# A change to a kernel

A Trainium2 kernel in raw Bass. Each change is traced through the code before it is run; then its result is given, and at the end why.

## The inputs

The reference program's inputs, by name, type and shape:

~~~text
L0_attn_x: float32 [4, 512, 128]
L0_attn_W_dq: float32 [64, 128]
L0_attn_W_uq: float32 [128, 64]
L0_attn_W_dkv: float32 [64, 128]
L0_attn_W_uk: float32 [128, 64]
L0_attn_W_uv: float32 [128, 64]
L0_attn_W_o: float32 [128, 128]
L0_ffn_router_w: float32 [128, 8]
L0_ffn_w0_kernel: float32 [8, 128, 688]
L0_ffn_w1_kernel: float32 [8, 128, 688]
L0_ffn_wo_kernel: float32 [8, 688, 128]
L1_attn_Wq: float32 [128, 128]
L1_attn_Wk: float32 [128, 128]
L1_attn_Wv: float32 [128, 128]
L1_attn_Wo: float32 [128, 128]
L1_attn_bo: float32 [128]
L1_ffn_Wr1: float32 [128, 32]
L1_ffn_br1: float32 [32]
L1_ffn_Wr2: float32 [32, 8]
L1_ffn_br2: float32 [8]
L1_ffn_Ws1: float32 [128, 512]
L1_ffn_bs1: float32 [512]
L1_ffn_Ws2: float32 [512, 128]
L1_ffn_bs2: float32 [128]
L1_ffn_We1: float32 [8, 128, 512]
L1_ffn_be1: float32 [8, 512]
L1_ffn_We2: float32 [8, 512, 128]
L1_ffn_be2: float32 [8, 128]
~~~

## The kernel

This version passes the check below. Parts that the changes do not touch are left out, as marked.

~~~python
from contextlib import ExitStack
import concourse.bass as bass
from concourse import mybir
F32 = mybir.dt.float32
F32R = mybir.dt.float32r
BF16 = mybir.dt.bfloat16
ALU = mybir.AluOpType
ACT = mybir.ActivationFunctionType
AX = mybir.AxisListType.X
P = 128
BATCH, SEQ, C = 4, 512, 128
TOK = BATCH * SEQ
TILES = TOK // P
QT = SEQ // P
BLOCKS = TOK // 512
EPS = 1e-5
G, E = 8, 8
GTOK = TOK // G
CAP = (int(2.0 * GTOK / E) + 3) // 4 * 4
# ... lines 20 to 23 left out
SLOTS = E * CAP
# ... lines 25 to 27 left out
HID1 = 512
ICH = HID1 // P
E1 = E + 1
# ... lines 31 to 36 left out
HD = C // NH
# ... lines 38 to 46 left out
MAX_SECOND = {0: 1, 2: 4, 4: 7, 7: 11}
WEIGH = [(kt, q, q + (SEQ - P * kt) // 2) for kt in range(QT) for q in (P * kt, P * kt + (SEQ - P * kt) // 2)][:5]
# ... lines 49 to 57 stand in the diff
    CONST_AT[_name] = (CONST_N, CONST_N + _n)
    CONST_N += _n
def constants():
    import numpy as np
    t = np.zeros((P, CONST_N), np.float32)
    def part(name):
# ... lines 64 to 81 left out
class Chain:
    def __init__(self, eng, sem):
        self.eng, self.sem, self.n, self.i, self.per = eng, sem, 0, None, 0
    def step(self, ins):
        self.need(self.mark(ins))
    def mark(self, ins):
        ins.then_inc(self.sem, 1)
        self.n += 1
        return self.n
    def need(self, n):
        self.eng.wait_ge(self.sem, n if self.i is None else self.i * self.per + n)
# ... lines 93 to 98 left out
def program(nc, a, const, out):
    ctx = ExitStack()
    with ctx:
        where = {}
        def sb(name, shape, dt=F32):
            where[name] = -(-nc.sbuf_base // 32) * 32
            return ctx.enter_context(nc.sbuf_tensor(name, shape, dt))
        def over(name, under, skip, shape, dt):
            return nc.alloc_sbuf_tensor_at(name, shape, dt, offset=where[under] + skip)
        def sem(name):
            return ctx.enter_context(nc.semaphore(name))
# ... lines 110 to 125 stand in the diff
        X = sb("X", [P, TILES, C])
        normed = sb("normed", [P, 2 * TOK])
        XN = normed[:, 0:TOK].rearrange("p (t c) -> p t c", t=TILES)
        XT = normed[:, TOK:2 * TOK]
        XTH = over("xt_high", "normed", 4 * TOK, [P, TOK], F32R)
        XTL = over("xt_low", "normed", 0, [P, TOK], F32R)
        stats = sb("stats", [P, TILES, 6])
        mv = sb("mv", [P, TILES, 2])
        std = sb("std", [P, TILES])
        rstd = sb("rstd", [P, TILES])
# ... lines 136 to 162 left out
        wr1_l = sb("wr1_l", [P, RH], F32R)
# ... lines 164 to 167 left out
        u1 = sb("u1", [P, E1, HID1])
        d1 = sb("d1", [P, E1, ICH, C])
        u1l = over("u1_low", "u1", 0, [P, E1, HID1], F32R)
        d1l = over("d1_low", "d1", 0, [P, E1, ICH, C], F32R)
        u1h = over("u1_high", "aarena", 0, [P, E1, HID1], F32R)
        d1h = over("d1_high", "warena", 0, [P, E1, ICH, C], F32R)
# ... lines 174 to 186 left out
        part, total = eo_f[:, TOK:TOK + 512], eo_f[:, TOK + 512:TOK + 1024]
        wT = eo_f[0:VW, TOK + 1024:TOK + 1024 + TOK // 2].bitcast(BF16)
        awk, at = {}, 0
        for n, rows, cols in (("dq", KVL, C), ("uq", C, KVL), ("dkv", KVL, C), ("uk", C, KVL), ("uv", C, KVL),
                              ("o", C, C), ("q1", C, C), ("k1", C, C), ("v1", C, C), ("o1", C, C),
                              ("uqT", KVL, C), ("woT0", C, C), ("mqT", C, C), ("keffT", KVL, C), ("veff", KVL, C), ("be1_rows", E1 * ICH, P), ("be2_rows", E1, C)):
# ... lines 193 to 214 left out
        o_T = sb("o_T", [P, 4 * P])
        o_rows = ei_f[:, TOK:2 * TOK].rearrange("p (t c) -> p t c", t=TILES)
# ... lines 217 to 222 left out
        heads_d = nc.dram_tensor("heads_d", (BATCH, NH, SEQ, HD), F32).ap()
        orec = sb("orec", [P, 16])
        otmp = sb("otmp", [P, 16, HD])
        prepared = [(uqT, KVL, C), (woT0, C, C), (wq_rep[:, :, 0:3, :], C, C), (mqT, C, C), (keffT, KVL, C), (veff, KVL, C),
                    (wk_rep[:, :, 0:3, :], C, C), (wv[:, :], C, C)] + \
                   [(wqkv[:, C * n:C * n + C], C, C) for n in range(3)] + \
                   [(woT1[:, :], C, C), (be1c[:, :, :].rearrange("p e c -> p (e c)"), P, E1 * ICH), (be2c[:, :], P, E1)]
# ... lines 230 to 237 stand in the diff
        split_h, split_l = sem("split_h"), sem("split_l")
        F0 = ("logits shifted ex m1 p1 m1c p2 gates disp disp_ps ei w_up0 w_up1 up gelu hid down eo cmb "
              "eot_ps eot ct_ps ct out x")
        F1 = ("ones_row h1_ps h1 logits shifted ex dlt e2 wpad wt_ps wt wb_ps wb up silu hi rest_s rest down shared "
              "wout sum out x")
        AT = ("v_ps v va a_full a_hi a_free qk mx_ps mx nm_hi nm nm_dma st exp pv os heads")
        MX = "qkv_ps qkv prod max sub ex pv_free pv o o_out rows ot_ps ot out_ps x"
        PH = [sems("f0a", F0), sems("at0", AT), sems("f0b", F0),
              sems("f1a", F1), sems("at1", MX), sems("f1b", F1)]
        for half, s in enumerate(PH):
# ... lines 248 to 252 left out
        def head_products(u, slot, q0, q1):
            n = q1 - q0
            q4 = qk_t[:, slot, 0:C].rearrange("p (q d) -> p q d", q=NH)[:, q0:q1, :].unsqueeze(2).to_broadcast([P, n, NH, HD])
# ... lines 256 to 266 stand in the diff
                for part in range(2):
                    eng.dma_start(qs[j][MROW + part:MROW + part + 97:32, :].bitcast(F32), nm[:, part, :].bitcast(F32))\
                       .then_inc(s["nm_dma"], 16)
        @block.sync
        def _(sp):
# ... lines 272 to 278 stand in the diff
                sp.dma_start(w0_s[n], a["L0_ffn_w0_kernel"][e, :, :].rearrange("e m h -> m (e h)"))\
                  .then_inc(s[f"w_up{n}"], 16)
                sp.dma_start(w1_s[n], a["L0_ffn_w1_kernel"][e, :, :].rearrange("e m h -> m (e h)"))\
# ... lines 282 to 285 left out
                sp.dma_start(wo_s[n][0:HSZ[-1], HCH - 1, :], wo[HP * (HCH - 1):HID0, :]).then_inc(s[f"w_up{n}"], 16)
            def experts(s):
                for n in range(2):
                    load_expert(s, n, n)
                with sp.Fori(0, E // 2 - 1) as i:
                    for n in range(2):
                        sp.wait_ge(s["down"], 2 * i + n + 1)
# ... lines 293 to 298 left out
            def mixing(s):
                with sp.Fori(0, BATCH) as i:
                    for n in range(4):
                        sp.wait_ge(s["o"], 4 * i + n + 1)
# ... lines 303 to 305 left out
                    sp.wait_ge(s["o_out"], 64 * i + 64)
                    rows = heads_d[bass.ds(i, 1), :, :, :].rearrange("b h s d -> (b h s d)")
# ... lines 308 to 313 stand in the diff
            mixing(PH[4])
            for q in range(4):
                sp.wait_ge(PH[5]["x"], q + 1)
                sp.dma_start(out.rearrange("b (t p) c -> p (b t) c", p=P)[:, 4 * q:4 * q + 4, :],
                             X[:, 4 * q:4 * q + 4, :]).then_inc(x_out, 16)
            sp.wait_ge(x_out, 64)
        @block.gpsimd
        def _(pool):
# ... lines 322 to 326 left out
            pool.memset(wpad[:, :, :], 0.0).then_inc(zeros_up, 1)
            def combine_rows(s):
                pool.wait_ge(s["gates"], 1)
                for t in range(TILES):
# ... lines 331 to 336 left out
                    pool.tensor_tensor(cmb[:, t % 4, :], cmb_tmp[:, 0, :], cmb_tmp[:, 1, :], ALU.add).then_inc(s["cmb"], 1)
# ... lines 338 to 373 left out
                def step(u, j, first=False, last=False):
                    if not last:
                        products(u + 1, (j + 1) % 4)
                    if not first:
                        weigh(u - 1, (j + 3) % 4)
                    less_max(u, j)
# ... lines 380 to 392 left out
            def split_weights():
                for n in range(SPLITS):
                    full, hi, lo = expert_weights(n)
                    pool.wait_ge(split_h, n + 1)
                    pool.tensor_tensor(lo, full, hi.bitcast(F32), ALU.subtract).then_inc(split_l, 1)
                pool.wait_ge(split_l, SPLITS)
            def mixture1(s):
                bias_row(s)
                for k in range(BLOCKS * ICH):
                    pool.wait_ge(s["silu"], k + 1)
                    pool.tensor_tensor(hid_l[:, k % RING, :], hid_f[:, k % RING, :],
                                       hid_h[:, k % RING, :].bitcast(F32), ALU.subtract).then_inc(s["rest_s"], 1)
                def add(i, e):
# ... lines 406 to 410 left out
                    pool.tensor_tensor(total if e == E - 1 else part, part, wout[:, e % 2, :], ALU.add).then_inc(s["sum"], 1)
# ... lines 412 to 418 left out
            combine_rows(PH[2])
            split_weights()
            mixture1(PH[3])
            mixing(PH[4])
# ... lines 423 to 428 stand in the diff
                act.dma_start(awk[n], a[name]).then_inc(aw_in, 16)
            act.dma_start(bo_r[:, :], a["L1_attn_bo"].rearrange("(o c) -> o c", o=1)).then_inc(aw_in, 16)
            f1 = "L1_ffn_"
            act.dma_start(be1_rows[0:E * ICH, :], a[f1 + "be1"].rearrange("e (c p) -> (e c) p", p=P)).then_inc(aw_in, 16)
            act.dma_start(be1_rows[E * ICH:E1 * ICH, :], a[f1 + "bs1"].rearrange("(c p) -> c p", p=P)).then_inc(aw_in, 16)
            act.dma_start(be2_rows[0:E, :], a[f1 + "be2"]).then_inc(aw_in, 16)
            act.dma_start(be2_rows[E:E + 1, :], a[f1 + "bs2"].rearrange("(o c) -> o c", o=1)).then_inc(aw_in, 16)
            act.dma_start(wr1[:, :], a[f1 + "Wr1"]).then_inc(f1_in, 16)
# ... lines 437 to 457 stand in the diff
                dst, rows, cols = prepared[k]
                act.wait_ge(prep_ps, k + 1)
                src = B[k % 2][0:rows, 0:cols]
                if k in repeated:
                    src = src.rearrange("p (h d) -> p h d", h=NH).unsqueeze(2).to_broadcast([P, NH, 3, HD])
                act.activation(dst, src, ACT.Copy).then_inc(prep_sb, 1)
            def mixture0(s, first):
# ... lines 465 to 467 left out
                if first:
                    act.wait_ge(zeros_up, 1)
                for g in range(G):
                    act.wait_ge(s["disp_ps"], g + 1)
                    act.activation(ei[:, :, g, :], B[5 + g % 2].rearrange("p (e c) -> p e c", e=E), ACT.Copy)\
                       .then_inc(s["ei"], 1)
                    if first:
# ... lines 475 to 480 stand in the diff
                            m = HSZ[c]
                            k = 2 * HCH * i + HCH * n + c
                            act.wait_ge(s["up"], k + 1)
# ... lines 484 to 486 left out
                        act.wait_ge(s["down"], 2 * i + n + 1)
                        act.activation(eo[:, :, bass.ds(2 * i + n, 1), :].rearrange("p g e c -> p g (e c)"),
                                       B[4].rearrange("p (g c) -> p g c", g=G), ACT.Copy).then_inc(s["eo"], 1)
                for g in range(G):
# ... lines 491 to 498 stand in the diff
                    act.wait_ge(s["h1_ps"], q + 1)
# ... lines 500 to 503 left out
                def hidden(k, ring, e, c, high):
                    act.wait_ge(s["up"], k + 1)
# ... lines 506 to 513 left out
                for q in range(BLOCKS):
                    act.wait_ge(s["wt_ps"], q + 1)
                    act.activation(wT[:, 512 * q:512 * q + 512], B[q % 2][0:VW, :], ACT.Copy).then_inc(s["wt"], 1)
                def expert(i, e):
                    for c in range(ICH):
                        hidden(BLOCKS * ICH + E * ICH * i + ICH * e + c, (ICH * e + c) % RING, e, c, c + 1 < ICH)
                        if c == 1:
                            act.wait_ge(s["wb_ps"], E * i + e + 1)
                            if not (isinstance(i, int) and i == 0 and e < 2):
                                act.wait_ge(s["wout"], E * i + e - 1)
# ... lines 524 to 532 stand in the diff
                    act.wait_ge(s["a_full"], n + 1)
                    if isinstance(n, int) and 2 <= n < 6:
# ... lines 535 to 541 left out
                def step(u, j, base, do):
                    n = base
                    for x in range(8):
                        kt, rp = x // 2, x % 2
                        q0 = P * kt
                        act.wait_ge(s["st"], 8 * u + x + 1)
                        act.activation(pt[:, kt, 2 * rp:2 * rp + 2, q0:SEQ], pairs[1 + rp][:, :, q0:SEQ],
                                       ACT.Exp, scale=SCALE).then_inc(s["exp"], 1)
                        if x in (0, 4) and "a" in do:
                            hi(n, x // 4)
                            n += 1
                        if x == 1 and "o" in do:
                            act.wait_ge(s["pv"], u)
                            act.activation(osb, B[7], ACT.Copy).then_inc(s["os"], 1)
                        if x == 2 and "m" in do:
                            max_hi(n, u + 1, (j + 1) % 4)
                            n += 1
# ... lines 559 to 561 left out
                for q in range(4):
                    act.wait_ge(s["v_ps"], q + 1)
                    act.activation(vtok[:, 4 * q:4 * q + 4, :].rearrange("p t c -> p (t c)"), B[2 + q], ACT.Copy)\
                       .then_inc(s["v"], 1)
                step(0, 0, 7, "am")
                with act.Fori(0, 3) as i:
# ... lines 568 to 577 stand in the diff
                    act.wait_ge(s["qkv_ps"], u + 1)
                    if not (isinstance(u, int) and u < 4):
# ... lines 580 to 582 left out
                    act.activation(vT_t[:, j, :, :].rearrange("p d h -> p h d"),
                                   B[2 + j % 2][:, 2 * C:3 * C].rearrange("p (h d) -> p h d", h=NH), ACT.Copy)\
                       .then_inc(s["qkv"], 1)
                def exponentials(u, j):
                    act.wait_ge(s["sub"], u + 1)
                    act.activation(pr_t[:, j, :, :], sc_t[:, j, :, :], ACT.Exp, scale=SCALE).then_inc(s["ex"], 1)
                def turned(b):
                    act.wait_ge(s["ot_ps"], b + 1)
                    act.activation(o_T[:, :], B[0], ACT.Copy).then_inc(s["ot"], 1)
                for u in range(2):
                    evacuate(u, u)
                for u in range(4):
                    evacuate(u + 2, (u + 2) % 4)
                    exponentials(u, u)
                with act.Fori(0, BATCH - 2) as i:
# ... lines 598 to 600 left out
                    turned(i)
                for u in range(12, TILES):
# ... lines 603 to 610 stand in the diff
            mixture1(PH[3])
            mixing(PH[4])
            mixture1(PH[5])
        @block.vector
        def _(dve):
            ch = Chain(dve, vec_self)
            def bc(col, n=E):
                return col.unsqueeze(2).to_broadcast([P, TILES, n])
# ... lines 619 to 649 stand in the diff
                ch.step(dve.tensor_reduce(top[:, :], lps, AX, ALU.max))
                dve.tensor_tensor(lg[:, :, :], lps, bc(top[:, :]), ALU.subtract).then_inc(s["shifted"], 1)
# ... lines 652 to 663 left out
            def slots(ps, one_hot, slot):
                ch.step(dve.tensor_tensor(tmp8[:, :, :], ps, bce(SLOT0), ALU.add))
# ... lines 666 to 673 stand in the diff
                first_max(raw, gate1, m1)
                ch.step(dve.scalar_tensor_tensor(rest[:, :, :], m1[:, :, :], 0.5, raw[:, :, :], ALU.is_lt, ALU.mult))
# ... lines 676 to 696 left out
                with dve.Fori(0, E // 2) as i:
                    for n in range(2):
                        for c in range(HCH):
# ... lines 700 to 703 left out
                            if c in TURN:
                                k = TURN.index(c)
                                dve.wait_ge(s["ct_ps"], 4 * i + 2 * n + k + 1)
                                dve.tensor_copy(wide[:, bass.ds(4 * i + 2 * n + k, 1), :].rearrange("p t s -> p (t s)"),
# ... lines 708 to 713 stand in the diff
                ins = dve.scalar_tensor_tensor(xq, ps, 0.5, xq, ALU.mult, ALU.add)
                ins.then_inc(s["x"], 1)
                dve.wait_ge(s["x"], q + 1)
            def mixture1(s):
# ... lines 718 to 722 left out
                dve.tensor_tensor(e2t[:, :], gate2[:, :], gate1[:, :], ALU.subtract).then_inc(s["dlt"], 1)
# ... lines 724 to 735 left out
                for i in range(BLOCKS):
                    dve.wait_ge(s["down"], i + 1)
                    dve.tensor_scalar(shared[:, 512 * i:512 * i + 512], B[SHARED_BANK[i]], be2c[:, E:E1], None, ALU.add)\
                       .then_inc(s["shared"], 1)
                def low(i, e, c):
                    k = (ICH * e + c) % RING
                    dve.wait_ge(s["silu"], BLOCKS * ICH + E * ICH * i + ICH * e + c + 1)
# ... lines 743 to 746 left out
                def high(i, e):
                    k = (ICH * e + ICH - 1) % RING
                    dve.wait_ge(s["silu"], BLOCKS * ICH + E * ICH * i + ICH * (e + 1))
                    dve.tensor_copy(hid_h[:, k, :], hid_f[:, k, :]).then_inc(s["hi"], 1)
                def weigh(i, e):
                    dve.wait_ge(s["down"], BLOCKS + E * i + e + 1)
# ... lines 753 to 755 left out
                    dve.scalar_tensor_tensor(wout[:, e % 2, :], B[6 + e % 2], be2c[:, e:e + 1], wb[:, e % 2, :],
                                             ALU.add, ALU.mult).then_inc(s["wout"], 1)
# ... lines 758 to 762 left out
                def add_out(i):
                    dve.wait_ge(s["out"], i + 1)
                    xq = X[:, bass.ds(4 * i, 4), :].rearrange("p t c -> p (t c)")
                    dve.scalar_tensor_tensor(xq, B[5], 0.5, xq, ALU.mult, ALU.add).then_inc(s["x"], 1)
                def block(i, first=False, last=False):
                    for e in range(E):
# ... lines 769 to 775 left out
                        if more:
# ... lines 777 to 782 stand in the diff
                low(0, 0, ICH - 1)
                block(0, first=True)
                with dve.Fori(1, BLOCKS - 1) as i:
# ... lines 786 to 794 stand in the diff
                    dst, lo = ((qs, Q_LO), (ks, K_LO))[k]
                    dve.scalar_tensor_tensor(dst[j], qk_hi[:, k, :].bitcast(F32), lo, B[projected(n)], ALU.mult, ALU.add)\
                       .then_inc(s["a_free"], 1)
                def max_lo(n, u, j):
                    dve.wait_ge(s["nm_hi"], u + 1)
                    dve.scalar_tensor_tensor(nm[:, 1, :], B[6][0:4, :], -1.0, nm[:, 0, :].bitcast(F32),
                                             ALU.mult, ALU.subtract).then_inc(s["nm"], 1)
# ... lines 802 to 811 left out
                def heads_out(n, u):
                    dve.wait_ge(s["a_full"], n + 1)
                    if not (isinstance(u, int) and u == 0):
                        dve.wait_ge(s["heads"], u)
# ... lines 816 to 819 left out
                def heads_add(n, u, b, j):
                    dve.wait_ge(s["a_free"], n + 1)
                    o4 = otmp[:, :, :].rearrange("p (t r) d -> p t (r d)", r=4)
                    cols = slice(4 * HD * j, 4 * HD * (j + 1))
                    xs = X[:, bass.ds(4 * b, 4), cols]
                    dve.tensor_tensor(xs, xs, o4, ALU.add).then_inc(s["heads"], 1)
                def step(u, b, j, base, do):
                    n = base
                    for x in range(8):
                        if "b" in do:
                            maxima(u + 2, (j + 2) % 4, MAX_FIRST[x])
                        if x == 7 and "o" in do:
                            heads_add(n - 1, u - 1, b if j else b - 1, (j + 3) % 4)
                        if x in (1, 5) and "a" in do:
                            split(n, u + 3, (j + 3) % 4, x // 4)
                            n += 1
                        if x == 3 and "m" in do:
                            max_lo(n, u + 1, (j + 1) % 4)
                            n += 1
                        if x == 6 and "o" in do:
                            heads_out(n, u - 1)
                            n += 1
                        if "b" in do and x in MAX_SECOND:
                            maxima(u + 2, (j + 2) % 4, MAX_SECOND[x])
# ... lines 844 to 854 left out
                with dve.Fori(0, 3) as i:
                    ch.loop(i, 4)
# ... lines 857 to 870 stand in the diff
                    dve.tensor_reduce(pvs[:, j % 2, :, :], p4, AX, ALU.add).then_inc(s["pv_free"], 1)
# ... lines 872 to 876 left out
                def step(u, j, score=True, total=True, out=True):
                    summed = ch.n
                    if score:
                        dve.wait_ge(s["qkv"], u + 1)
                        made = ch.mark(dve.tensor_tensor(*head_products(u, j, 0, NH - POOL_HEADS), ALU.mult))
                    if out:
                        ch.need(summed)
                        inverse = ch.mark(dve.reciprocal(hrec[:, (j + 2) % 4, :], hsum[:, (j + 2) % 4, :]))
                        outputs(u - 2, (j + 2) % 4)
                    if score:
                        ch.need(made)
                        dve.wait_ge(s["prod"], u + 1)
                        p4 = prod[:, j % 2, :].rearrange("p (q k d) -> p q k d", q=NH, k=NH)
                        reduced = ch.mark(dve.tensor_reduce(sc_t[:, j, :, :], p4, AX, ALU.add))
                    if out:
                        ch.need(inverse)
                        divide(u - 2, (j + 2) % 4)
                    if score:
                        ch.need(reduced)
                        dve.tensor_reduce(hmax[:, j, :], sc_t[:, j, :, :], AX, ALU.max).then_inc(s["max"], 1)
                    if total:
                        dve.wait_ge(s["ex"], u)
                        ch.mark(dve.tensor_reduce(hsum[:, (j + 3) % 4, :], pr_t[:, (j + 3) % 4, :, :], AX, ALU.add))
                def add_out(b):
                    dve.wait_ge(s["out_ps"], b + 1)
                    xq = X[:, bass.ds(4 * b, 4), :].rearrange("p t c -> p (t c)")
                    dve.tensor_tensor(xq, B[1], xq, ALU.add).then_inc(s["x"], 1)
                step(0, 0, total=False, out=False)
                step(1, 1, out=False)
                step(2, 2)
                step(3, 3)
                with dve.Fori(0, BATCH - 2) as i:
                    ch.loop(i, 16)
                    for n in range(4):
# ... lines 911 to 923 stand in the diff
            mixture0(PH[2], False)
            mixture1(PH[3])
            mixing(PH[4])
# ... lines 927 to 933 stand in the diff
                     (2, uqT, w["dq"]),
# ... lines 935 to 940 left out
            def give(k):
                need, lhsT, rhs = gives[k]
                _, rows, cols = prepared[k]
# ... lines 944 to 951 left out
            def norm(s):
                for t in range(TILES):
                    pe.wait_ge(ln["xn"], TILES * s["half"] + t + 1)
                    if t % 4 == 0 and t >= 8:
                        pe.wait_ge(ln["xt"], BLOCKS * s["half"] + t // 4 - 1)
                        if s["split"] is not None:
                            pe.wait_ge(ln["xl"], BLOCKS * s["split"] + t // 4 - 1)
                    ins = pe.transpose(B[(t // 4) % 2][:, P * (t % 4):P * (t % 4) + P], XN[:, t, :], IDENT)
                    if t % 4 == 3:
                        ins.then_inc(ln["xt_ps"], 1)
            def xt_tile(t):
                return XT[:, P * t:P * t + P]
            def mixture0(s, first):
# ... lines 965 to 1002 left out
                with pe.Fori(0, E // 2) as i:
                    for n in range(2):
                        pe.wait_ge(s[f"w_up{n}"], 64 * i + 64)
                        xin = ei[:, bass.ds(2 * i + n, 1), :, :].rearrange("p e g c -> p (e g c)")
                        def down(c):
# ... lines 1008 to 1032 left out
                pe.wait_ge(s["ct"], TILES)
# ... lines 1034 to 1052 left out
            def mixture1(s):
                norm(s)
                def parts(out, wh, wl, xh, xl, start=True, stop=True):
                    pe.matmul(out, wh, xh, start=start, stop=False)
                    pe.matmul(out, wh, xl, start=False, stop=False)
                    return pe.matmul(out, wl, xh, start=False, stop=stop)
                pe.wait_ge(split_l, 1)
                for q in range(BLOCKS):
                    pe.wait_ge(ln["xt"], BLOCKS * s["half"] + q + 1)
                    pe.wait_ge(ln["xl"], BLOCKS * s["split"] + q + 1)
                    if q >= 2:
                        pe.wait_ge(s["h1"], q - 1)
                    cols = slice(512 * q, 512 * q + 512)
                    parts(B[4 + q % 2][0:RH, :], wr1_h[:, :], wr1_l[:, :], XTH[:, cols], XTL[:, cols]).then_inc(s["h1_ps"], 1)
                pe.wait_ge(s["ones_row"], 1)
                pe.wait_ge(s["h1"], BLOCKS)
# ... lines 1069 to 1071 left out
                def up(k, block, e, c):
                    if not (isinstance(k, int) and k < ICH):
                        pe.wait_ge(s["silu"], k - ICH + 1)
                    cols = bass.ds(512 * block, 512)
                    h = slice(P * c, P * c + P)
                    parts(B[c], u1h[:, e, h], u1l[:, e, h], XTH[:, cols], XTL[:, cols]).then_inc(s["up"], 1)
                def down(bank, ring, e, c):
                    return parts(bank, d1h[:, e, c, :], d1l[:, e, c, :], hid_h[:, ring, :], hid_l[:, ring, :],
                                 start=(c == 0), stop=(c == ICH - 1))
                pe.wait_ge(split_l, SPLITS)
# ... lines 1082 to 1138 left out
            def attention(s):
# ... lines 1140 to 1159 left out
                def rows(u, j, g):
# ... lines 1161 to 1199 left out
                def step(u, b, j, base, do):
                    n = base
                    pe.wait_ge(s["a_free"], base)
                    pe.wait_ge(s["nm_dma"], 32 * (u + 1))
                    for x in range(8):
                        if "b" in do:
                            rows(u + 2, (j + 2) % 4, MAX_FIRST[x])
                        scores(u, j, x)
                        if x == 0 and "a" in do:
                            project(n, b + 1 if j else b, (j + 3) % 4, 0)
                            n += 1
                        if x == 2 and "m" in do:
                            max_rows(n, u + 1, (j + 1) % 4)
                            n += 1
                        if x == 4 and "a" in do:
                            project(n, b + 1 if j else b, (j + 3) % 4, 1)
                            n += 1
                        if x == 6 and "o" in do:
                            heads_turn(n, u - 1)
                            n += 1
                        if "b" in do and x in MAX_SECOND:
                            rows(u + 2, (j + 2) % 4, MAX_SECOND[x])
                        if x < 2 and "o" in do:
                            weigh(u - 1, (j + 3) % 4, *WEIGH_LAST[x])
                        if x > 2:
                            weigh(u, j, *WEIGH[x - 3])
# ... lines 1226 to 1249 left out
            def mixing(s):
                norm(s)
                def project(b):
                    pe.wait_ge(s["rows"], 16 * b + 16)
                    for k in range(4):
                        ins = pe.transpose(B[0][:, P * k:P * k + P], o_rows[:, 4 * b + k, :], IDENT)
                    ins.then_inc(s["ot_ps"], 1)
                    pe.wait_ge(s["ot"], b + 1)
                    if b > 0:
                        pe.wait_ge(s["x"], b)
                    for k in range(4):
                        o = B[1][:, P * k:P * k + P]
                        pe.matmul(o, o_T[:, P * k:P * k + P], woT1[:, :], start=True, stop=False)
                        ins = pe.matmul(o, ones[:, :], bo_r[:, :], start=False, stop=True)
                    ins.then_inc(s["out_ps"], 1)
                for t in range(TILES):
                    pe.wait_ge(ln["xt"], BLOCKS * s["half"] + t // 4 + 1)
# ... lines 1267 to 1285 left out
def kernel(**inputs):
# ... lines 1287 to 1296 left out
    const = nc.dram_tensor("in_const", (P, CONST_N), F32, kind="ExternalInput").ap()
# ... lines 1298 to 1301 left out
~~~

## The check

Each version is built for the chip and then run in the instruction-level simulator with its race detector on. The run must end, and the outputs must be finite and agree with the reference within bounds. A version can fail by a data race, a semaphore race, a deadlock, NaN or inf, wrong values, a read of memory that it has not written, or a refusal by the build. The simulator fills memory that was never written with NaN and refuses most reads of bytes that still belong to an earlier tile.

## Change 1, to the kernel above

~~~diff
--- before.py
+++ after.py
@@ -49,9 +49,12 @@
 WEIGH_LAST = [(QT - 2, SEQ - P, SEQ), (QT - 1, SEQ - P, SEQ)]
 VW = 32
 F1_LOADS = E + 7
-SPLITS = 2 * E1 + 1
-CONST_PARTS = [("ident", P), ("iota", SLOTS), ("upper", P), ("mask_qk", P), ("mask_kq", P),
-               ("sel", E * P), ("rev", E), ("slot0", E), ("q_lo", 1), ("k_lo", 1), ("k_one", 1)]
+EARLY = 4 * SLOTS // HID1
+SPLIT_ORDER = [("up", e) for e in range(EARLY)] + [("router", 0)] + [("up", e) for e in range(EARLY, E1)] + \
+              [("down", e) for e in range(E1)]
+SPLITS = len(SPLIT_ORDER)
+CONST_PARTS = [("ident", P), ("upper", P), ("mask_qk", P), ("mask_kq", P), ("rev", E), ("slot0", E),
+               ("q_lo", 1), ("k_lo", 1), ("k_one", 1), ("iota", SLOTS), ("sel", E * P)]
 CONST_AT = {}
 CONST_N = 0
 for _name, _n in CONST_PARTS:
@@ -110,16 +113,16 @@
         def sems(phase, names):
             return {n: sem(f"{phase}_{n}") for n in names.split()}
         K = sb("consts", [P, CONST_N])
-        def const_part(name):
+        def const_part(name, rows=P):
             lo, hi = CONST_AT[name]
-            return K[:, lo:hi]
+            return K[0:rows, lo:hi]
         IDENT, IOTA = const_part("ident"), const_part("iota")
         REV, SLOT0 = const_part("rev"), const_part("slot0")
         Q_LO, K_LO, K_ONE = const_part("q_lo"), const_part("k_lo"), const_part("k_one")
         ident_b = sb("ident_b", [P, P], BF16)
         upper_b = sb("upper_b", [P, P], BF16)
         ones_b = sb("ones_b", [P, P], BF16)
-        sel_b = sb("sel_b", [P, E * P], BF16)
+        sel_b = sb("sel_b", [VW, E * P], BF16)
         mask_qk_b = sb("mask_qk_b", [P, P], BF16)
         mask_kq_b = sb("mask_kq_b", [P, P], BF16)
         ones = sb("ones", [1, P])
@@ -230,8 +233,8 @@
         repeated = (2, 6)
         pairs = [ctx.enter_context(nc.psum_tensor(f"banks{n}", [P, 2, 512], F32)) for n in range(4)]
         B = [pairs[n // 2][:, n % 2, :] for n in range(8)]
-        x_in, const_in, aw_in, f0_in, f1_in, consts_up, zeros_up, x_out = [
-            sem(n) for n in "x_in const_in aw_in f0_in f1_in consts_up zeros_up x_out".split()]
+        x_in, ident_in, const_in, aw_in, f0_in, f1_in, consts_up, zeros_up, x_out = [
+            sem(n) for n in "x_in ident_in const_in aw_in f0_in f1_in consts_up zeros_up x_out".split()]
         vec_self, act_self, pool_self = sem("vec_self"), sem("act_self"), sem("pool_self")
         prep_ps, prep_sb = sem("prep_ps"), sem("prep_sb")
         ln = sems("ln", "var std xn xt_ps xt xl")
@@ -256,11 +259,12 @@
             k4 = qk_t[:, slot, C:2 * C].rearrange("p (k d) -> p k d", k=NH).unsqueeze(1).to_broadcast([P, n, NH, HD])
             return prod[:, slot % 2, :].rearrange("p (q k d) -> p q k d", q=NH, k=NH)[:, q0:q1, :, :], q4, k4
         def expert_weights(n):
-            if n == 0:
+            which, e = SPLIT_ORDER[n]
+            if which == "router":
                 return wr1[:, :], wr1_h[:, :], wr1_l[:, :]
-            if n <= E1:
-                return u1[:, n - 1, :], u1h[:, n - 1, :], u1l[:, n - 1, :]
-            return [w[:, n - 1 - E1, :, :].rearrange("p c o -> p (c o)") for w in (d1, d1h, d1l)]
+            if which == "up":
+                return u1[:, e, :], u1h[:, e, :], u1l[:, e, :]
+            return [w[:, e, :, :].rearrange("p c o -> p (c o)") for w in (d1, d1h, d1l)]
         def nm_dmas(eng, s, units):
             for u, j in units:
                 eng.wait_ge(s["nm"], u + 1)
@@ -272,7 +276,9 @@
             xv = a["L0_attn_x"].rearrange("b (t p) c -> p (b t) c", p=P)
             for q in range(4):
                 sp.dma_start(X[:, 4 * q:4 * q + 4, :], xv[:, 4 * q:4 * q + 4, :]).then_inc(x_in, 16)
-            sp.dma_start(K[:, :], const).then_inc(const_in, 16)
+            sel_at, _ = CONST_AT["sel"]
+            sp.dma_start(K[:, P:sel_at], const[:, P:sel_at]).then_inc(const_in, 16)
+            sp.dma_start(K[0:VW, sel_at:], const[0:VW, sel_at:]).then_inc(const_in, 16)
             sp.dma_start(rw[:, :], a["L0_ffn_router_w"]).then_inc(f0_in, 16)
             def load_expert(s, n, e):
                 e = bass.ds(e, 1)
@@ -308,6 +314,12 @@
                     sp.dma_start(o_rows[:, bass.ds(4 * i, 4), :], rows.rearrange("(t p c) -> p t c", p=P, c=C))\
                       .then_inc(s["rows"], 16)
             experts(PH[0])
+            f1 = "L1_ffn_"
+            sp.dma_start(u1[:, 0:E, :], a[f1 + "We1"].rearrange("e c i -> c e i")).then_inc(f1_in, 16)
+            sp.dma_start(u1[:, E, :], a[f1 + "Ws1"]).then_inc(f1_in, 16)
+            for e in range(E):
+                sp.dma_start(d1[:, e, :, :], a[f1 + "We2"][e].rearrange("(c p) o -> p c o", p=P)).then_inc(f1_in, 16)
+            sp.dma_start(d1[:, E, :, :], a[f1 + "Ws2"].rearrange("(c p) o -> p c o", p=P)).then_inc(f1_in, 16)
             maxima(PH[1])
             sp.wait_ge(PH[0]["down"], E)
             experts(PH[2])
@@ -423,6 +435,7 @@
             mixture1(PH[5])
         @block.scalar
         def _(act):
+            act.dma_start(IDENT, const[:, 0:P]).then_inc(ident_in, 16)
             for n, name in (("dq", "L0_attn_W_dq"), ("uq", "L0_attn_W_uq"), ("dkv", "L0_attn_W_dkv"),
                             ("uk", "L0_attn_W_uk"), ("uv", "L0_attn_W_uv"), ("o", "L0_attn_W_o"),
                             ("q1", "L1_attn_Wq"), ("k1", "L1_attn_Wk"), ("v1", "L1_attn_Wv"), ("o1", "L1_attn_Wo")):
@@ -437,21 +450,19 @@
             act.dma_start(br1c[:, :], a[f1 + "br1"].rearrange("(p o) -> p o", o=1)).then_inc(f1_in, 16)
             act.dma_start(wr2[0:RH, :], a[f1 + "Wr2"]).then_inc(f1_in, 16)
             act.dma_start(wr2[RH:RH + 1, :], a[f1 + "br2"].rearrange("(o e) -> o e", o=1)).then_inc(f1_in, 16)
-            act.dma_start(u1[:, 0:E, :], a[f1 + "We1"].rearrange("e c i -> c e i")).then_inc(f1_in, 16)
-            act.dma_start(u1[:, E, :], a[f1 + "Ws1"]).then_inc(f1_in, 16)
-            for e in range(E):
-                act.dma_start(d1[:, e, :, :], a[f1 + "We2"][e].rearrange("(c p) o -> p c o", p=P)).then_inc(f1_in, 16)
-            act.dma_start(d1[:, E, :, :], a[f1 + "Ws2"].rearrange("(c p) o -> p c o", p=P)).then_inc(f1_in, 16)
+            roots = 0
+            def norm_std(t0, t1):
+                nonlocal roots
+                roots += 1
+                act.wait_ge(ln["var"], roots)
+                act.activation(std[:, t0:t1], std[:, t0:t1], ACT.Sqrt).then_inc(ln["std"], 1)
             def norm(s):
-                act.wait_ge(ln["var"], s["half"] + 1)
-                act.activation(std[:, :], std[:, :], ACT.Sqrt).then_inc(ln["std"], 1)
                 for q in range(4):
                     act.wait_ge(ln["xt_ps"], BLOCKS * s["half"] + q + 1)
                     dst = XT if s["split"] is None else XTH
                     act.activation(dst[:, 512 * q:512 * q + 512], B[q % 2], ACT.Copy).then_inc(ln["xt"], 1)
-            def high_weights():
-                act.wait_ge(f1_in, 16 * F1_LOADS)
-                for n in range(SPLITS):
+            def high_weights(first, last):
+                for n in range(first, last):
                     full, hi, _ = expert_weights(n)
                     act.activation(hi, full, ACT.Copy).then_inc(split_h, 1)
             def take(k):
@@ -475,6 +486,9 @@
                         for k in range(2 * g, min(2 * g + 2, len(prepared))):
                             take(k)
                 act.sem_inc(s["eo"], 1)
+                if not first:
+                    act.wait_ge(f1_in, 16 * F1_LOADS)
+                    high_weights(0, EARLY)
                 with act.Fori(0, E // 2) as i:
                     for n in range(2):
                         for c in range(HCH):
@@ -491,8 +505,11 @@
                     act.wait_ge(s["eot_ps"], g + 1)
                     act.activation(ei[:, g, :, :].rearrange("p a b -> p (a b)"), B[g % 2], ACT.Copy)\
                        .then_inc(s["eot"], 1)
-                if not first:
-                    high_weights()
+                    if not first:
+                        high_weights(EARLY + 2 * g, min(EARLY + 2 * g + 2, SPLITS))
+                    if g % 2 and g > 1:
+                        norm_std(4 * (g // 2 - 1), 4 * (g // 2))
+                norm_std(TILES - 4, TILES)
             def mixture1(s):
                 norm(s)
                 for q in range(BLOCKS):
@@ -524,9 +541,15 @@
                             act.activation(wb[:, e % 2, :], B[4], ACT.Copy).then_inc(s["wb"], 1)
                 for e in range(E):
                     expert(0, e)
-                with act.Fori(1, BLOCKS) as i:
+                with act.Fori(1, BLOCKS - 1) as i:
                     for e in range(E):
                         expert(i, e)
+                for e in range(E):
+                    expert(BLOCKS - 1, e)
+                    if e == 5 and s["half"] + 1 < len(PH):
+                        norm_std(0, TILES - 4)
+                if s["half"] + 1 < len(PH):
+                    norm_std(TILES - 4, TILES)
             def attention(s):
                 norm(s)
                 def hi(n, k):
@@ -568,10 +591,12 @@
                     for n in range(4):
                         step(4 * i + 1 + n, (1 + n) % 4, 10 + 16 * i + 4 * n, "amo")
                 step(13, 1, 58, "mo")
+                norm_std(0, TILES - QT)
                 step(14, 2, 60, "mo")
                 step(15, 3, 62, "o")
                 act.wait_ge(s["pv"], UNITS)
                 act.activation(osb, B[7], ACT.Copy).then_inc(s["os"], 1)
+                norm_std(TILES - QT, TILES)
             def mixing(s):
                 norm(s)
                 def evacuate(u, j):
@@ -603,8 +628,13 @@
                     if u + 2 < TILES:
                         evacuate(u + 2, (u + 2) % 4)
                     exponentials(u, u % 4)
+                    if u == 13:
+                        norm_std(0, TILES - 8)
                 turned(BATCH - 2)
+                norm_std(TILES - 8, TILES - 4)
                 turned(BATCH - 1)
+                norm_std(TILES - 4, TILES)
+            norm_std(0, TILES)
             mixture0(PH[0], True)
             attention(PH[1])
             mixture0(PH[2], False)
@@ -619,31 +649,36 @@
             def bce(row):
                 return row.unsqueeze(1).to_broadcast([P, TILES, E])
             def tables():
-                dve.wait_ge(const_in, 16)
+                dve.wait_ge(ident_in, 16)
+                dve.wait_ge(const_in, 32)
                 dve.tensor_copy(ident_b[:, :], IDENT)
                 dve.tensor_copy(upper_b[:, :], const_part("upper"))
-                dve.tensor_copy(sel_b[:, :], const_part("sel"))
+                dve.tensor_copy(sel_b[:, :], const_part("sel", VW))
                 dve.tensor_copy(mask_qk_b[:, :], const_part("mask_qk"))
                 dve.tensor_copy(mask_kq_b[:, :], const_part("mask_kq")).then_inc(consts_up, 1)
-            def norm(s):
-                for t in range(TILES):
+            parts = 0
+            def norm_stats(t0, t1):
+                nonlocal parts
+                for t in range(t0, t1):
                     ins = dve.bn_stats(stats[:, t, :], X[:, t, :])
                 ch.step(ins)
-                for t in range(TILES):
+                for t in range(t0, t1):
                     ins = dve.bn_aggr(mv[:, t, :], stats[:, t, :])
                 ch.step(ins)
-                dve.tensor_scalar(std[:, :], mv[:, :, 1], EPS, None, ALU.add).then_inc(ln["var"], 1)
-                dve.wait_ge(ln["std"], s["half"] + 1)
-                ch.step(dve.reciprocal(rstd[:, :], std[:, :]))
-                for t in range(TILES):
+                parts += 1
+                dve.tensor_scalar(std[:, t0:t1], mv[:, t0:t1, 1], EPS, None, ALU.add).then_inc(ln["var"], 1)
+            def norm_apply(t0, t1, part):
+                dve.wait_ge(ln["std"], part)
+                ch.step(dve.reciprocal(rstd[:, t0:t1], std[:, t0:t1]))
+                for t in range(t0, t1):
                     dve.tensor_scalar(XN[:, t, :], X[:, t, :], mv[:, t, 0:1], rstd[:, t:t + 1], ALU.subtract, ALU.mult)\
                        .then_inc(ln["xn"], 1)
-                if s["split"] is not None:
-                    for q in range(BLOCKS):
-                        dve.wait_ge(ln["xt"], BLOCKS * s["half"] + q + 1)
-                        cols = slice(512 * q, 512 * q + 512)
-                        dve.tensor_tensor(XTL[:, cols], B[q % 2], XTH[:, cols].bitcast(F32), ALU.subtract)\
-                           .then_inc(ln["xl"], 1)
+            def norm(s):
+                for q in range(BLOCKS):
+                    dve.wait_ge(ln["xt"], BLOCKS * s["half"] + q + 1)
+                    cols = slice(512 * q, 512 * q + 512)
+                    dve.tensor_tensor(XTL[:, cols], B[q % 2], XTH[:, cols].bitcast(F32), ALU.subtract)\
+                       .then_inc(ln["xl"], 1)
             def softmax(s, bank):
                 dve.wait_ge(s["logits"], 1)
                 lps = bank[:, 0:TILES * E].rearrange("p (t e) -> p t e", e=E)
@@ -666,8 +701,9 @@
                 ch.step(dve.tensor_tensor(tmp8[:, :, :], tmp8[:, :, :], one_hot[:, :, :], ALU.mult))
                 return dve.tensor_reduce(slot[:, :], tmp8[:, :, :], AX, ALU.add)
             def mixture0(s, first):
-                norm(s)
                 if first:
+                    norm_stats(0, TILES)
+                    norm_apply(0, TILES, parts)
                     tables()
                 dve.sem_inc(s["hid"], 2)
                 softmax(s, B[2])
@@ -708,6 +744,10 @@
                                                 B[5 + k]).then_inc(s["ct"], 1)
                 for q in range(BLOCKS):
                     add_half(s, q, B[OUT0[q]])
+                    if q > 0:
+                        norm_apply(4 * q - 4, 4 * q, parts)
+                    norm_stats(4 * q, 4 * q + 4)
+                norm_apply(TILES - 4, TILES, parts)
             def add_half(s, q, ps):
                 dve.wait_ge(s["out"], q + 1)
                 xq = X[:, 4 * q:4 * q + 4, :].rearrange("p t c -> p (t c)")
@@ -777,6 +817,12 @@
                             low(*nxt, ICH - 1)
                         if e == 2 and not first:
                             add_out(i - 1)
+                        if last and s["half"] + 1 < len(PH):
+                            if e == 3:
+                                dve.wait_ge(s["x"], BLOCKS - 1)
+                                norm_stats(0, TILES - 4)
+                            if e == 5:
+                                norm_apply(0, TILES - 4, parts)
                 for c in range(ICH - 1):
                     low(0, 0, c)
                 high(0, 0)
@@ -786,9 +832,11 @@
                     block(i)
                 block(BLOCKS - 1, last=True)
                 add_out(BLOCKS - 1)
-                dve.wait_ge(s["x"], BLOCKS)
+                if s["half"] + 1 < len(PH):
+                    dve.wait_ge(s["x"], BLOCKS)
+                    norm_stats(TILES - 4, TILES)
+                    norm_apply(TILES - 4, TILES, parts)
             def attention(s):
-                norm(s)
                 def split(n, u, j, k):
                     dve.wait_ge(s["a_full"], n + 1)
                     dve.wait_ge(s["a_hi"], 2 * u + k + 1)
@@ -857,14 +905,19 @@
                     for n in range(4):
                         step(4 * i + 1 + n, i + (1 + n) // 4, (1 + n) % 4, 10 + 16 * i + 4 * n, "abmo")
                     ch.end(3)
+                done = TILES - QT
                 step(13, 3, 1, 58, "bmo")
+                dve.wait_ge(s["heads"], 13)
+                norm_stats(0, done)
                 step(14, 3, 2, 60, "mo")
+                norm_apply(0, done, parts)
                 step(15, 3, 3, 62, "o")
                 heads_out(63, UNITS - 1)
                 heads_add(63, UNITS - 1, 3, 3)
                 dve.wait_ge(s["heads"], UNITS)
+                norm_stats(done, TILES)
+                norm_apply(done, TILES, parts)
             def mixing(s):
-                norm(s)
                 def outputs(u, j):
                     dve.wait_ge(s["pv"], u + 1)
                     p4 = pvp[:, j % 2, :].rearrange("p (q d k) -> p q d k", q=NH, d=HD)
@@ -911,13 +964,23 @@
                         step(4 * i + n + 4, n)
                     add_out(i)
                     ch.end(BATCH - 2)
-                for n in range(4):
-                    step(12 + n, n)
+                step(12, 0)
+                dve.wait_ge(s["x"], BATCH - 2)
+                norm_stats(0, TILES - 8)
+                step(13, 1)
+                norm_apply(0, TILES - 8, parts)
+                step(14, 2)
+                step(15, 3)
                 add_out(BATCH - 2)
                 step(16, 0, score=False)
+                dve.wait_ge(s["x"], BATCH - 1)
+                norm_stats(TILES - 8, TILES - 4)
                 step(17, 1, score=False, total=False)
+                norm_apply(TILES - 8, TILES - 4, parts)
                 add_out(BATCH - 1)
                 dve.wait_ge(s["x"], BATCH)
+                norm_stats(TILES - 4, TILES)
+                norm_apply(TILES - 4, TILES, parts)
             dve.wait_ge(x_in, 64)
             mixture0(PH[0], True)
             attention(PH[1])
@@ -927,7 +990,7 @@
             mixture1(PH[5])
         @block.tensor
         def _(pe):
-            pe.wait_ge(const_in, 16)
+            pe.wait_ge(ident_in, 16)
             w = awk
             gives = [(0, None, w["uq"]), (0, None, w["o"]),
                      (1, w["dq"], uqT),
~~~

### Trace

1. The hunks, in order.
- Constants: EARLY, SPLIT_ORDER, SPLITS, CONST_PARTS order.
- `const_part` gains rows; `sel_b` shrinks to VW=32 rows.
- New semaphore `ident_in`.
- `expert_weights` follows SPLIT_ORDER (u1/u1h/u1l, d1 set, wr1 set).
- SP: consts in two DMAs on `const_in`; u1 and d1 loads move here, on `f1_in`.
- ACT: IDENT load; u1/d1 loads removed; `norm_std` in parts; `high_weights(first, last)` called in mixture0; sqrt calls in attention, mixing and mixture1.
- DVE: `tables` waits changed; `norm_stats`/`norm_apply` spread into the ends of the phases; `norm` keeps only XTL; the mixture1, attention and mixing tails change.
- PE: the opening wait becomes `ident_in`.

2. Constants. GTOK=256, CAP=64, SLOTS=512, so EARLY=4. SPLIT_ORDER is up 0..3, router at index 4, up 4..8, down 0..8: SPLITS=19, equal to the former 2*9+1. `high_weights(0,4)` then g=0..7 with (4+2g, 6+2g) reaches 4..19, the last one min(20,19). All 19 are covered once, in order.

3. Loads. `f1_in` must reach 16*15. ACT keeps wr1, br1c and two wr2 loads, which is 4; SP issues 2+8+1=11; the sum is 15. ACT waits for the full total before any split, so no partial count is used there. `const_in` gets 2*16 and DVE waits 32, also the full total. SP loads `K[0:VW, sel_at:]`, and DVE copies exactly rows 0..31 of sel. PE's opening wait is now for IDENT only. Some other readers of `K` sit in left-out lines and cannot be checked.

4. Square roots against statistics: can the two counters disagree? Opening: one each over 0..16. mixture0 on DVE gives stats (0,4),(4,8),(8,12),(12,16); ACT at g=3,5,7 gives the first three and then the last. mixture1 for PH[3]: (0,12),(12,16) on both sides. Attention: (0,12),(12,16) on both. mixing: (0,8),(8,12),(12,16) on both. The ranges match, and `parts` is taken when the call is made.

5. Does mixture1's last block deadlock? DVE at e=3 waits `s["x"]` for 3; add_out(2) was issued at e=2. ACT's sqrt follows expert(3,5) and needs only that statistic. DVE's apply at e=5 needs ACT to finish expert 5, whose `wout` wait is 24+5-1=28, the weigh of e=3. No cycle shows in the printed lines.

6. XN shares bytes with XTL: does the early apply overwrite XTL still in use? XN tiles 0..11 are columns 0..1535, blocks 0..2. The last block reads columns 1536..2047, tiles 12..15, which are rewritten only after add_out(3). That output follows the last block's matmuls, so the layout keeps them apart.

7. Router weights. Writers: ACT writes `wr1_h`, and pool runs `for n in range(SPLITS): ... pool.wait_ge(split_h, n + 1)` with `.then_inc(split_l, 1)`. Old order: n=0 was the router, so `split_l` = 1 meant `wr1_l` was written. New order: n=0 is up 0 (value 1), up 3 gives 4, and the router gives 5.

The reader is PE in mixture1: `pe.wait_ge(split_l, 1)`, followed by `parts(B[4 + q % 2][0:RH, :], wr1_h[:, :], wr1_l[:, :], ...)`. No hunk touches that wait. Value 1 now proves only `u1l[:, 0]`.

8. Does another wait order pool's write of `wr1_l` before this read? Before the first h1 matmul PE waits `ln["xn"]` (DVE), `ln["xt"]` (ACT) and `ln["xl"]` (DVE). ACT has issued `split_h` 5 by then, but that flows from ACT to pool and not back. Pool's `s["cmb"]` signals in PH[2] precede `split_weights` in pool's program. Pool's `ones_row` follows the full `split_l` wait, yet PE waits for it only after the h1 loop. `pe.wait_ge(split_l, SPLITS)` comes later still. Nothing printed gives PE the fifth increment. The Trainium skill's overview says engines run in parallel and synchronize only through semaphores, so the GpSimd write and the TensorE read of `wr1_l` are unordered. In time, pool may well be past split 5; the ordering is absent either way.

9. Next-phase transposes against late PSUM readers. In mixing, `add_out(b)` reads `B[1]`. Formerly every `xn` came after the last add_out. Now DVE issues `norm_apply(0, 8)` after step(13), so `xn` for tiles 0..7 of PH[5] counts before add_out(3) runs. On PE, project(3) signals `out_ps` 4; then `norm` of PH[5] waits only for `xn`, and at t=4 `pe.transpose(B[(t // 4) % 2]...)` writes `B[1]`. Its `xt` wait begins at t=8. Project waits `s["x"]` for b=3 only before its own write. Unless the left-out end of mixing waits for x=4, PE overwrites bank 1 while DVE reads it. The Trainium skill's PSUM page says a TensorE write against a VectorE read on one bank and quadrant is a collision. B[0] closes: PE waited for `ot` 4 inside project(3).

10. Early high weights: u1h[:, 0:4] is 4*2048=8192 bytes at the front of aarena, written after the ei copies of PH[2]. What lies there is in left-out lines; EARLY's formula suits a ring of four SLOTS rows. No finding.

11. Weighing. The stale `split_l` threshold in PH[3] comes first and holds on every schedule, because no signal path exists in the printed lines. The bank-1 overlap in PH[4]/PH[5] is second, of the same class, and depends on a left-out tail. Counts, sqrt pairing and the XN/XTL layout close. The forecast is a data race on `wr1_l` between pool's subtract and PE's router matmul.

Verdict before the run: it fails with a data race (chance of passing: 5 in 100).

### Result

The version failed with a data race.

~~~text
RaceCondition: Single-core race (core 0)
READ(wr1_l) without proper synchronization with prior op WRITE(wr1_l) which is Pool instruction #135, but this READ is only synchronized with Pool instructions through #131.
Prior Instruction I-577 :  PL TensorTensor wait:S[split_h]>=5 out=[dt.float32r@wr1_l_set:[[32, 128], [1, 32]]] in=[dt.float32@wr1_set:[[32, 128], [1, 32]], dt.float32@wr1_h_set:[[32, 128], [1, 32]]] op=AluOpType.subtract  update:S[split_l]++1
Current Instruction I-7901 :  PE Matmult out=[dt.float32@banks2_set:[[1024, 32], [1, 512]]] in=[dt.float32r@xt_high_49_set:[[2048, 128], [1, 512]], dt.float32r@wr1_l_set:[[32, 128], [1, 32]]] start_tensor_calc=False stop_tensor_calc=True tile_size=(128, 32) tile_position=(0, 0)  update:S[f1a_h1_ps]++1
~~~

## Trying a fix

Step 7 names the fault: Pool #135, waiting `split_h` for 5, writes `wr1_l`; PE's I-7901 is ordered only through Pool #131, four subtracts earlier. The h1 wait needs the router's position plus one. Step 9's unguarded `B[1]` needs PH[4]'s fourth `x`.

~~~diff
--- before.py
+++ after.py
@@ -1020,4 +1020,6 @@
                         if s["split"] is not None:
                             pe.wait_ge(ln["xl"], BLOCKS * s["split"] + t // 4 - 1)
+                    if t == 4 and s["half"] == len(PH) - 1:
+                        pe.wait_ge(PH[4]["x"], BATCH)
                     ins = pe.transpose(B[(t // 4) % 2][:, P * (t % 4):P * (t % 4) + P], XN[:, t, :], IDENT)
                     if t % 4 == 3:
@@ -1120,5 +1122,5 @@
                     pe.matmul(out, wh, xl, start=False, stop=False)
                     return pe.matmul(out, wl, xh, start=False, stop=stop)
-                pe.wait_ge(split_l, 1)
+                pe.wait_ge(split_l, SPLIT_ORDER.index(("router", 0)) + 1)
                 for q in range(BLOCKS):
                     pe.wait_ge(ln["xt"], BLOCKS * s["half"] + q + 1)
~~~

The router sits at index 4, so PE now waits for `split_l` 5, which Pool reaches without help from `mixture1`. The second wait needs only `add_out(3)`, which follows `out_ps` 4, already issued by PE, so no cycle arises. PH[3] and PH[4] tails remain unrun, and their left-out lines may hide another bank or SBUF overlap; the printed ones close. Chance of passing: 83 in 100.

The patched version passed the check.

The run confirms the `split_l` wait; the patched version was not run on a chip. That wait cures the fault. The guard in `norm` was never tested alone, and calling `B[1]` "unguarded" guessed at mixing's left-out tail. It gives up PH[5]'s transposes from tile 4 running before `add_out(3)`. The forecast's "needs only `add_out(3)`" is too narrow: `norm_apply(TILES - 8, TILES - 4, parts)` before it waits for ACT's root.

## Why change 1 failed

A wait does not cover increments that come after those it counts; that is in the code, and the Trainium skill's overview adds that engines run in parallel and synchronize only through semaphores. Before the change the router was item 0, so the first increment followed its write and the threshold was exact. The order is missing on a chip too. If Pool lagged, PE would multiply by what `wr1_l` held before Pool wrote it; that timing is not run.

The trace in hindsight. The forecast before the first run was right. Steps 7 and 8 decided it, and both hold.

Step 9's second suspicion rested on mixing's left-out tail. The failing run stopped earlier and did not test it, and the patched version passed with a guard at that place, so neither run shows whether the overlap was real. Step 10 on aarena also rested on left-out lines; the patched version keeps that layout and passed, which supports its "No finding".

To carry over. When a change reorders the work that counts up one semaphore, recompute every wait on that semaphore, including those in lines the diff does not touch, from the new position of the item each reader needs.
